# A change to a kernel

A Trainium2 kernel in Tile for eight cores. Each change is traced through the code before it is run; then its result is given, and at the end why.

## The reference

~~~python
import numpy as np
import jax
import jax.numpy as jnp
def _softmax(x, axis=-1):
    return jax.nn.softmax(x, axis=axis)
def _gelu(x):
    return jax.nn.gelu(x, approximate=True)
def _silu(x):
    return jax.nn.silu(x)
def _sigmoid(x):
    return jax.nn.sigmoid(x)
def _layernorm(x, axis=-1, eps=1e-5):
    m = jnp.mean(x, axis=axis, keepdims=True)
    v = jnp.var(x, axis=axis, keepdims=True)
    return (x - m) / jnp.sqrt(v + eps)
def _scatter_add(tgt, idx, src, axis=0):
    return tgt.at[idx].add(src)
def _segment_sum(src, seg, n):
    return jax.ops.segment_sum(src, seg, n)
kernel_name = 'mk_adj_resnorm_d2_adj_512_93d0dd'
def setup_float32(seed: int = 0):
    np.random.seed(seed)
    _w = jnp.asarray
    def _rec_inputs():
        import jax
        import jax.numpy as jnp
        _gk = jax.random.key(0)
        x = -0.0002928 + 1 * jax.random.normal(jax.random.fold_in(_gk, 1), (4096, 512), jnp.float32)
        _a = jax.random.bernoulli(jax.random.fold_in(_gk, 2), 0.00390625, (4096, 4096))
        _a = jnp.logical_or(_a, jnp.swapaxes(_a, -1, -2))
        _a = jnp.logical_or(_a, jnp.eye(4096, dtype=bool))
        _af = _a.astype(jnp.float32)
        _af = _af * jax.random.uniform(jax.random.fold_in(_gk, 3), (4096, 4096), jnp.float32, 0.05, 5.41998)
        adj = _af
        return x, adj
    x, adj = _rec_inputs()
    def _L0_gnn_setup():
        import jax, jax.numpy as jnp
        import numpy as np
        N = 8192
        D = 512
        EPS = 1e-12
        key = jax.random.key(0)
        k1, k2 = jax.random.split(key)
        cur = jax.random.normal(k1, (N, D), dtype=jnp.float32)
        incidence_m = jax.random.normal(k2, (N, N), dtype=jnp.float32)
        return {'cur': cur, 'incidence_m': incidence_m}
    _L0_gnn_all = _L0_gnn_setup()
    _L0_gnn_in = {k: v for k, v in _L0_gnn_all.items() if k in ()}
    del _L0_gnn_all
    def _L1_gnn_setup():
        import jax, jax.numpy as jnp
        import numpy as np
        N = 4096
        D_IN = 512
        D_OUT = 512
        key = jax.random.key(0)
        k1, k2, k3 = jax.random.split(key, 3)
        X = jax.random.normal(k1, (N, D_IN), dtype=jnp.float32)
        A = jax.random.uniform(k2, (N, N), dtype=jnp.float32)
        W = jax.random.normal(k3, (D_OUT, D_IN), dtype=jnp.float32) * (1.0 / np.sqrt(D_IN))
        return {'X': X, 'A': A, 'W': W}
    _L1_gnn_all = _L1_gnn_setup()
    _L1_gnn_in = {k: v for k, v in _L1_gnn_all.items() if k in ('W', )}
    del _L1_gnn_all
    return {
        "x": x,
        "adj": adj,
        "L1_gnn_W": _L1_gnn_in["W"],
    }
def reference_float32(x, adj, L1_gnn_W):
    import jax
    import jax.numpy as jnp
    def _L0_gnn_ref(cur, incidence_m):
        import jax, jax.numpy as jnp
        import numpy as np
        N = 8192
        D = 512
        EPS = 1e-12
        mask = incidence_m > 0
        head = jax.lax.stop_gradient(mask.astype(incidence_m.dtype))
        head = head / jnp.maximum(jnp.sqrt(jnp.sum(head * head, axis=-1, keepdims=True)), EPS)
        inc = incidence_m + head
        edge_fea = inc @ cur
        edge_degree = jnp.sum(inc, axis=-1, keepdims=True)
        return edge_fea / edge_degree
    def _L1_gnn_ref(X, A, W):
        import jax, jax.numpy as jnp
        import numpy as np
        N = 4096
        D_IN = 512
        D_OUT = 512
        A2 = A + jnp.eye(A.shape[0], dtype=A.dtype)
        dscale = jnp.diagonal(A2) ** (-0.5)
        temp = A2 @ X @ W.T
        A_norm = dscale[:, None] * A2 * dscale[None, :]
        return jax.nn.relu(A_norm @ temp)
    x = _layernorm(x + _L0_gnn_ref(x, adj), axis=-1)
    x = _layernorm(x + _L1_gnn_ref(x, adj, L1_gnn_W), axis=-1)
    return x
def setup_inputs():
    return {k: jnp.asarray(v).astype(jnp.bfloat16) for k, v in setup_float32(0).items()}
def reference(**inputs):
    out = reference_float32(**{k: v.astype(jnp.float32) for k, v in inputs.items()})
    return jax.tree.map(lambda v: v.astype(jnp.bfloat16), out)
~~~

## The kernel

This version passes the check below.

~~~python
import concourse.bass as bass
from concourse import mybir
from concourse.masks import make_identity
from concourse.replica_groups import get_cc_xor_peer_info
F32 = mybir.dt.float32
BF = mybir.dt.bfloat16
ALU = mybir.AluOpType
ACTF = mybir.ActivationFunctionType
ET = mybir.EngineType
P = 128
D = 512
N = 4096
M = 4
KT = 32
C = 8
GROUPS = [list(range(8))]
def input_shard_spec():
    return {"adj": (("core_a", "core_b", "hbm"), None)}
def kernel(tc, ins, outs):
    nc = tc.nc
    x, adj, w = ins["x"], ins["adj"], ins["L1_gnn_W"]
    out = outs[0]
    pid = nc.sync.partition_id()
    pidp = nc.gpsimd.partition_id()
    with (
        tc.sbuf_pool(name="const", bufs=1) as const,
        tc.sbuf_pool(name="big", bufs=1) as big,
        tc.sbuf_pool(name="incp", bufs=1) as incp,
        tc.sbuf_pool(name="work", bufs=2) as work,
        tc.sbuf_pool(name="small", bufs=4) as small,
        tc.psum_pool(name="ptr", bufs=2) as ptr,
        tc.psum_pool(name="pacc", bufs=4) as pacc,
        tc.psum_pool(name="pw", bufs=2) as pw,
    ):
        x_t = x[:, :].rearrange("(t p) d -> p t d", p=P)
        adjT = [big.tile([P, KT, P], BF, name=f"adjT{m}") for m in range(M)]
        x_sb = [big.tile([P, C, D], BF, name=f"x_sb{c}") for c in range(4)]
        g1 = [big.tile([P, 8, D], BF, name=f"g1_{m}") for m in range(M)]
        xown = const.tile([P, M, D], BF, name="xown")
        wT = const.tile([P, M, D], BF, name="wT")
        dblk = const.tile([P, M, P], BF, name="dblk")
        incT = [incp.tile([P, KT, P], BF, name=f"incT{m}", tag=f"inc{m}") for m in range(M)]
        row0 = incT[3][:].rearrange("p (c t) j -> p c (t j)", c=4)
        def load_T(m, parts=1):
            n = KT // parts
            for q in range(parts):
                nc.sync.dma_start_transpose(adjT[m][:, q * n:(q + 1) * n, :],
                                            adj[m * P:(m + 1) * P, q * n * P:(q + 1) * n * P])
        def load_x(h):
            nc.sync.dma_start(out=x_sb[h // 2][:, (h % 2) * 4:(h % 2) * 4 + 4, :], in_=x_t[:, h * 4:(h + 1) * 4, :])
        with tc.manual_schedule(engines={ET.SP}):
            for c in range(4):
                nc.sync.dma_start(out=row0[:, c, :], in_=adj[0:P, c * C * P:(c + 1) * C * P])
            load_T(1)
            for h in range(5):
                load_x(h)
            load_T(2)
            for h in range(5, 8):
                load_x(h)
            load_T(3)
            nc.sync.dma_start(out=xown[:], in_=x[bass.ds(pid * 512, 512), :].rearrange("(m p) d -> p m d", p=P))
            nc.sync.dma_start_transpose(wT[:], w[:, :])
            for m in range(M):
                nc.sync.dma_start(out=dblk[:, m, :], in_=adj[m * P:(m + 1) * P, bass.ds(pid * 512 + m * P, P)])
        ident = const.tile([P, P], BF, name="ident")
        make_identity(nc, ident[:])
        ones = const.tile([P, P], BF, name="ones")
        nc.vector.memset(ones[:], 1.0)
        wdum = const.tile([P, D], BF, name="wdum")
        nc.vector.memset(wdum[:], 1.0)
        ones32 = const.tile([P, 1], F32, name="ones32")
        nc.vector.memset(ones32[:], 1.0)
        epst = const.tile([P, 1], F32, name="epst")
        nc.vector.memset(epst[:], 1e-5)
        warm = const.tile([P, 1], F32, name="warm")
        nc.scalar.activation(out=warm[:], in_=epst[:], func=ACTF.Sqrt)
        x1own = [const.tile([P, D], BF, name=f"x1own{m}") for m in range(M)]
        town = [const.tile([P, D], BF, name=f"town{m}") for m in range(M)]
        x2own = [const.tile([P, D], BF, name=f"x2own{m}") for m in range(M)]
        rs_b = [const.tile([P, P], BF, name=f"rs_b{m}") for m in range(M)]
        rdeg = [const.tile([P, 1], F32, name=f"rdeg{m}") for m in range(M)]
        ds4 = const.tile([P, M], F32, name="ds4")
        rds4 = const.tile([P, M], F32, name="rds4")
        eps4 = const.tile([P, M], F32, name="eps4")
        ds_ = [ds4[:, m:m + 1] for m in range(M)]
        rds = [rds4[:, m:m + 1] for m in range(M)]
        eps2 = [eps4[:, m:m + 1] for m in range(M)]
        xs = [const.tile([P, D], F32, name=f"xs{m}") for m in range(M)]
        masks = [work.tile([P, KT, P], BF, name=f"mask{m}", tag="mask", bufs=2) for m in range(M)]
        pst = {}
        trs = {}
        def stats_dve(m):
            for h in range(2):
                sl = slice(h * 16, (h + 1) * 16)
                nc.vector.tensor_scalar(out=masks[m][:, sl, :], in0=adjT[m][:, sl, :], scalar1=0.0, scalar2=None,
                                        op0=ALU.is_gt)
        folded = {}
        def fold_mask(m):
            mf = work.tile([P, 16, P], BF, name="mf", tag="mf", bufs=1)
            nc.vector.tensor_tensor(out=mf[:], in0=masks[m][:, 0:16, :], in1=masks[m][:, 16:32, :], op=ALU.add)
            folded[m] = mf
        def cnt_pe(m, lo=0, hi=KT):
            if lo == 0:
                pst[m] = pw.tile([P, 1], F32, name="pc", tag="pw")
            pc = pst[m]
            src, n = (folded[m], 16) if m in folded else (masks[m], KT)
            for k in range(lo, min(hi, n)):
                nc.tensor.matmul(pc[:], lhsT=src[:, k, :], rhs=ones[:, 0:1], start=(k == 0), stop=(k == n - 1))
            if hi < KT:
                return
            s = small.tile([P, 1], F32, name="s")
            nc.scalar.activation(out=s[:], in_=pc[:], func=ACTF.Sqrt)
            nc.vector.tensor_scalar(out=s[:], in0=s[:], scalar1=1e-12, scalar2=None, op0=ALU.max)
            diag = small.tile([P, P], BF, name="diag")
            rs = small.tile([P, 1], F32, name="rs")
            nc.vector.reciprocal(out=rs[:], in_=s[:])
            nc.vector.tensor_scalar(out=diag[:], in0=ident[:], scalar1=rs[:], scalar2=None, op0=ALU.mult)
            cs = small.tile([P, 1], F32, name="cs")
            nc.scalar.copy(out=cs[:], in_=pc[:])
            pst[m] = (cs, rs, diag)
        def rs_pe(m):
            cs, rs, diag = pst[m]
            pb = pw.tile([P, P], F32, name="pb", tag="pw")
            nc.tensor.matmul(pb[:], lhsT=ones[:], rhs=diag[:], start=True, stop=True)
            nc.scalar.copy(out=rs_b[m][:], in_=pb[:])
        def asum_pool(m, part):
            if part == 0:
                trs[m] = work.tile([P, 16, P], F32, name="tr", tag="tr", bufs=1)
                nc.gpsimd.tensor_tensor(out=trs[m][:], in0=adjT[m][:, 0:16, :], in1=adjT[m][:, 16:32, :], op=ALU.add)
                return
            tr = trs[m]
            for h in ((8,), (4, 2))[part - 1]:
                nc.gpsimd.tensor_tensor(out=tr[:, 0:h, :], in0=tr[:, 0:h, :], in1=tr[:, h:2 * h, :], op=ALU.add)
            if part == 1:
                return
            trs[m] = small.tile([P, P], F32, name="trf")
            nc.gpsimd.tensor_tensor(out=trs[m][:], in0=tr[:, 0, :], in1=tr[:, 1, :], op=ALU.add)
        def asum_pe(m):
            cs, rs, diag = pst[m]
            pa = pw.tile([P, 1], F32, name="pa", tag="pw")
            nc.tensor.matmul(pa[:], lhsT=trs[m][:], rhs=ones32[:], start=True, stop=True)
            deg = small.tile([P, 1], F32, name="deg")
            nc.vector.scalar_tensor_tensor(out=deg[:], in0=cs[:], scalar=rs[:], in1=pa[:],
                                           op0=ALU.mult, op1=ALU.add)
            nc.vector.reciprocal(out=rdeg[m][:], in_=deg[:])
        def warm_pe(n):
            for _ in range(n):
                nc.tensor.matmul(accs0[3][:], lhsT=ones[:], rhs=wdum[:], start=True, stop=True)
        accs0 = [pacc.tile([P, D], F32, name=f"acc0_{m}", tag="acc") for m in range(M)]
        cnt4 = const.tile([P, 4], F32, name="cnt4")
        asum4 = const.tile([P, 4], F32, name="asum4")
        cnt0 = const.tile([P, 1], F32, name="cnt0")
        rs0 = const.tile([P, 1], F32, name="rs0")
        s0 = const.tile([P, 1], F32, name="s0")
        def count0(c):
            t2 = work.tile([P, C, P], BF, name="mtmp2", tag="mtmp2")
            nc.vector.tensor_scalar(out=t2[:].rearrange("p a b -> p (a b)"), in0=row0[:, c, :], scalar1=0.0,
                                    scalar2=0.0, op0=ALU.is_gt, op1=ALU.add, accum_out=cnt4[:, c:c + 1])
        def trans0(dst, src, c):
            pt = ptr.tile([P, C, P], BF, name="pt", tag="pt")
            for t in range(C):
                nc.tensor.transpose(pt[:, t, :], src[:, t * P:(t + 1) * P], ident[:])
            return lambda: nc.scalar.copy(out=dst[:, c * C:(c + 1) * C, :], in_=pt[:])
        def rs_0():
            nc.vector.tensor_reduce(out=cnt0[:], in_=cnt4[:], op=ALU.add, axis=mybir.AxisListType.X)
            nc.scalar.activation(out=s0[:], in_=cnt0[:], func=ACTF.Sqrt)
            nc.vector.tensor_scalar(out=s0[:], in0=s0[:], scalar1=1e-12, scalar2=None, op0=ALU.max)
            nc.vector.reciprocal(out=rs0[:], in_=s0[:])
        def inc0(c):
            t2 = work.tile([P, C * P], BF, name="n0", tag="mtmp2")
            nc.vector.tensor_scalar(out=t2[:], in0=row0[:, c, :], scalar1=0.0, scalar2=rs0[:],
                                    op0=ALU.is_gt, op1=ALU.mult)
            i0 = work.tile([P, C * P], BF, name="i0", tag="f", bufs=4)
            nc.vector.tensor_tensor(out=i0[:], in0=row0[:, c, :], in1=t2[:], op=ALU.add)
            return i0
        def rs_b0():
            diag = small.tile([P, P], BF, name="diag")
            nc.vector.tensor_scalar(out=diag[:], in0=ident[:], scalar1=rs0[:], scalar2=None, op0=ALU.mult)
            pst[0] = (cnt0, rs0, diag)
        def inc0T(c):
            sl = slice(c * C, (c + 1) * C)
            mk = work.tile([P, C, P], BF, name="mk", tag="f", bufs=4)
            nc.vector.tensor_scalar(out=mk[:], in0=adjT[0][:, sl, :], scalar1=0.0, scalar2=None, op0=ALU.is_gt)
            t2 = work.tile([P, C, P], BF, name="mtmp2", tag="mtmp2")
            nc.vector.tensor_tensor(out=t2[:], in0=mk[:], in1=rs_b[0][:].unsqueeze(1).broadcast_to([P, C, P]),
                                    op=ALU.mult)
            nc.vector.tensor_tensor(out=incT[0][:, sl, :], in0=adjT[0][:, sl, :], in1=t2[:], op=ALU.add)
        def asum0():
            for c in range(4):
                junk = work.tile([P, C * P], BF, name="j0", tag="mf", bufs=1)
                nc.scalar.activation(out=junk[:], in_=row0[:, c, :], func=ACTF.Copy, accum_out=asum4[:, c:c + 1])
        def deg0():
            a = small.tile([P, 1], F32, name="a0")
            nc.vector.tensor_reduce(out=a[:], in_=asum4[:], op=ALU.add, axis=mybir.AxisListType.X)
            deg = small.tile([P, 1], F32, name="deg")
            nc.vector.scalar_tensor_tensor(out=deg[:], in0=cnt0[:], scalar=rs0[:], in1=a[:],
                                           op0=ALU.mult, op1=ALU.add)
            nc.vector.reciprocal(out=rdeg[0][:], in_=deg[:])
        def make_inc(m, *cs):
            tmps = []
            for c in cs:
                t2 = work.tile([P, C, P], BF, name="mtmp2", tag="mtmp2")
                nc.vector.tensor_tensor(out=t2[:], in0=masks[m][:, c * C:(c + 1) * C, :],
                                        in1=rs_b[m][:].unsqueeze(1).broadcast_to([P, C, P]), op=ALU.mult)
                tmps.append(t2)
            for c, t2 in zip(cs, tmps):
                sl = slice(c * C, (c + 1) * C)
                nc.vector.tensor_tensor(out=incT[m][:, sl, :], in0=adjT[m][:, sl, :], in1=t2[:], op=ALU.add)
        def diag_add(m):
            blk = adjT[m][:, bass.ds(pidp * 4 + m, 1), :]
            nc.gpsimd.tensor_tensor(out=blk, in0=blk, in1=ident[:].unsqueeze(1), op=ALU.add)
        def diag_work():
            dg = const.tile([P, M], F32, name="dg")
            for m in range(M):
                junk = small.tile([P, P], F32, name="junkd", bufs=1)
                nc.vector.scalar_tensor_tensor(out=junk[:], in0=dblk[:, m, :], scalar=1.0, in1=ident[:],
                                               op0=ALU.mult, op1=ALU.mult, accum_out=dg[:, m:m + 1])
            nc.scalar.activation(out=rds4[:], in_=dg[:], func=ACTF.Sqrt, bias=1.0)
            nc.vector.tensor_scalar(out=eps4[:], in0=dg[:], scalar1=1.0, scalar2=1e-5, op0=ALU.add, op1=ALU.mult)
            nc.vector.reciprocal(out=ds4[:], in_=rds4[:])
        def bcast(cc, dst, src, slot):
            inc = cc.remote_dma_broadcast_einops(dst[:], src[:], remote_sem=slot, repeat="R p f -> S p R f")
            cc.wait_inc(slot, inc, acquire=[dst[:]])
        def mm0(m, *hs, ts=range(4)):
            for h in hs:
                for t in ts:
                    k = h * 4 + t
                    nc.tensor.matmul(accs0[m][:], lhsT=incT[m][:, k, :], rhs=x_sb[h // 2][:, k % C, :],
                                     start=(k == 0), stop=(k == KT - 1))
        ys = {}
        def post_y(m):
            y = work.tile([P, D], F32, name="y", tag="f", bufs=4)
            nc.vector.scalar_tensor_tensor(out=y[:], in0=accs0[m][:], scalar=rdeg[m][:], in1=xown[:, m, :],
                                           op0=ALU.mult, op1=ALU.add)
            ys[m] = y
        def post_bn(m):
            y = ys[m]
            st = small.tile([P, 6], F32, name="st")
            nc.vector.bn_stats(out=st[:], in_=y[:])
            mv = small.tile([P, 2], F32, name="mv")
            nc.vector.bn_aggr(out=mv[:], in_=st[:])
            sd = small.tile([P, 1], F32, name="sd")
            nc.scalar.activation(out=sd[:], in_=mv[:, 1:2], func=ACTF.Sqrt, bias=epst[:])
            ys[m] = (y, mv, sd)
        def post_b(cc, m):
            y, mv, sd = ys[m]
            rstd = small.tile([P, 1], F32, name="rstd")
            nc.vector.reciprocal(out=rstd[:], in_=sd[:])
            nb = small.tile([P, 1], F32, name="nb")
            nc.vector.tensor_scalar(out=nb[:], in0=mv[:, 0:1], scalar1=rstd[:], scalar2=-1.0,
                                    op0=ALU.mult, op1=ALU.mult)
            nc.scalar.activation(out=x1own[m][:], in_=y[:], func=ACTF.Identity, scale=rstd[:], bias=nb[:])
            bcast(cc, g1[m], x1own[m], cc.sems[m])
        def make_xs(m):
            nc.scalar.activation(out=xs[m][:], in_=x1own[m][:], func=ACTF.Copy, scale=rds[m])
        with tc.manual_schedule(engines={ET.PE, ET.Pool, ET.DVE, ET.Activation}):
            warm_pe(4)
            ev = []
            for c in range(2):
                count0(c)
                trans0(adjT[0], row0[:, c, :], c)()
            for c in range(2, 4):
                count0(c)
                ev.append(trans0(adjT[0], row0[:, c, :], c))
            rs_0()
            for e in ev:
                e()
            warm_pe(5)
            i0 = inc0(0)
            trans0(incT[0], i0, 0)()
            i0 = inc0(1)
            warm_pe(1)
            trans0(incT[0], i0, 1)()
            warm_pe(2)
            stats_dve(1)
            asum_pool(1, 0)
            asum_pool(1, 1)
            asum_pool(1, 2)
            rs_b0()
            cnt_pe(1)
            mm0(0, 0)
            rs_pe(0)
            rs_pe(1)
            mm0(0, 1)
            make_inc(1, 0)
            mm0(0, 2)
            make_inc(1, 1)
            asum0()
            inc0T(2)
            make_inc(1, 2)
            inc0T(3)
            mm0(1, 0, 1)
            mm0(0, 3)
            mm0(1, 2, 3)
            mm0(0, 4)
            mm0(1, 4)
            stats_dve(2)
            fold_mask(2)
            asum_pool(2, 0)
            asum_pool(2, 1)
            asum_pool(2, 2)
            make_inc(1, 3)
            mm0(0, 5)
            mm0(1, 5, ts=range(0, 1))
            cnt_pe(2)
            mm0(1, 5, ts=range(1, 4))
            mm0(0, 6, ts=range(0, 2))
            rs_pe(2)
            make_inc(2, 0, 1)
            asum_pool(3, 0)
            for m in range(M):
                nc.gpsimd.tensor_copy(out=g1[m][:, 0, 0:1], in_=adjT[m][:, KT - 1, 0:1])
            nc.gpsimd.tensor_copy(out=g1[0][:, 1, 0:1], in_=wT[:, 0, 0:1])
            with tc.collective(replica_groups=GROUPS, shared_outs=[g[:] for g in g1], sems=4) as cc:
                mm0(0, 6, ts=range(2, 4))
                asum_pe(1)
                mm0(0, 7)
                stats_dve(3)
                fold_mask(3)
                mm0(1, 6, 7)
                make_inc(2, 2)
                mm0(2, 0, 1)
                mm0(2, 2, ts=range(0, 2))
                cnt_pe(3)
                mm0(2, 2, ts=range(2, 4))
                make_inc(2, 3)
                mm0(2, 3)
                rs_pe(3)
                mm0(2, 4)
                make_inc(3, 0)
                deg0()
                post_y(0)
                post_bn(0)
                make_inc(3, 1)
                asum_pool(3, 1)
                asum_pool(3, 2)
                post_b(cc, 0)
                for m in range(3):
                    diag_add(m)
                make_inc(3, 2)
                post_y(1)
                post_bn(1)
                mm0(2, 5)
                asum_pe(2)
                make_inc(3, 3)
                post_b(cc, 1)
                mm0(2, 6, 7)
                diag_add(3)
                post_y(2)
                post_bn(2)
                post_b(cc, 2)
                diag_work()
                mm0(3, 0, 1, 2, 3, 4, 5)
                asum_pe(3)
                mm0(3, 6, 7)
                post_y(3)
                post_bn(3)
                post_b(cc, 3)
                for m in range(M):
                    make_xs(m)
        with tc.manual_schedule(engines={ET.PE, ET.Pool}):
            g2 = [incp.tile([P, 8, D], BF, name=f"g2_{m}", tag=f"inc{m}") for m in range(M)]
            wst = {}
            def unitT(acc, m, gg):
                for r in range(8):
                    for db in range(4):
                        nc.tensor.matmul(acc[:, db * P:(db + 1) * P], lhsT=g1[gg][:, r, db * P:(db + 1) * P],
                                         rhs=adjT[m][:, r * 4 + gg, :],
                                         start=(gg == 0 and r == 0 and db == 0),
                                         stop=(gg == 3 and r == 7 and db == 3))
            def w_a(m, acc):
                uT = work.tile([P, M, P], BF, name="uT")
                nc.scalar.copy(out=uT[:].rearrange("p a b -> p (a b)"), in_=acc[:])
                wst[m] = uT
            def w_c(cc, m):
                uT = wst[m]
                pt2 = pw.tile([P, D], F32, name="pt2", tag="pw")
                for q in range(M):
                    nc.tensor.matmul(pt2[:], lhsT=uT[:, q, :], rhs=wT[:, q, :], start=(q == 0), stop=(q == M - 1))
                nc.scalar.activation(out=town[m][:], in_=pt2[:], func=ACTF.Copy, scale=ds_[m])
                bcast(cc, g2[m], town[m], cc.sems[m])
            def unit(acc, g, m, gg):
                for r in range(8):
                    nc.tensor.matmul(acc[:], lhsT=adjT[m][:, r * 4 + gg, :], rhs=g[gg][:, r, :],
                                     start=(gg == 0 and r == 0), stop=(gg == 3 and r == 7))
            g3 = [big.tile([P, C, D], BF, name=f"x_sb{c}") for c in range(4)]
            out_t = out[:, :].rearrange("(r m p) d -> p m r d", m=M, p=P)
            def gather(cc, m, groups):
                for arm in tc.SwitchCoreId([ET.Pool], n=128):
                    rank = arm.logical % 8
                    if rank == 0:
                        if m == 0:
                            cc.wait_entry_barrier(synchronizes=[g3[m][:]])
                        for lo, hi, pieces in groups:
                            total = 0
                            for r in range(lo, hi):
                                peer = get_cc_xor_peer_info(arm.logical + r, r, node_id_4=arm.node_id_4)
                                total += bin(peer.peer_dma_mask).count("1")
                            for slot, c0, c1 in pieces:
                                cc.wait_inc(slot, total, acquire=[g3[m][:, lo:hi, c0:c1]])
                    else:
                        peer = get_cc_xor_peer_info(arm.logical, rank, node_id_4=arm.node_id_4)
                        (mine,) = [pieces for lo, hi, pieces in groups if lo <= rank < hi]
                        for slot, c0, c1 in mine:
                            cc.remote_dma(g3[m][:, rank, c0:c1], x2own[m][:, c0:c1], remote_sem=slot,
                                          pid=peer.peer_pid, routing_id=peer.peer_routing_id,
                                          dma_engine_mask=peer.peer_dma_mask)
            def final(cc, m, accs, cuts, groups):
                n = len(accs)
                v = work.tile([P, D], F32, name="v", tag="f", bufs=4)
                st = small.tile([P, 3, 6], F32, name="stf")
                for q, (acc, c0, c1) in enumerate(accs):
                    nc.vector.scalar_tensor_tensor(out=v[:, c0:c1], in0=acc[:, 0:c1 - c0], scalar=0.0,
                                                   in1=xs[m][:, c0:c1], op0=ALU.max, op1=ALU.add)
                    nc.vector.bn_stats(out=st[:, q, :], in_=v[:, c0:c1])
                mv = small.tile([P, 2], F32, name="mv")
                nc.vector.bn_aggr(out=mv[:], in_=st[:, 0:n, :])
                sd = small.tile([P, 1], F32, name="sd")
                nc.scalar.activation(out=sd[:], in_=mv[:, 1:2], func=ACTF.Sqrt, bias=eps2[m])
                rstd = small.tile([P, 1], F32, name="rstd")
                nc.vector.reciprocal(out=rstd[:], in_=sd[:])
                for c0, c1 in cuts:
                    nc.vector.tensor_scalar(out=x2own[m][:, c0:c1], in0=v[:, c0:c1], scalar1=mv[:, 0:1],
                                            scalar2=rstd[:], op0=ALU.subtract, op1=ALU.mult)
                gather(cc, m, groups)
                with tc.If(pid == 0):
                    nc.sync.dma_start(out=out_t[:, m, 0, :], in_=x2own[m][:])
                    for lo, hi, pieces in groups:
                        for _, c0, c1 in pieces:
                            nc.sync.dma_start(out=out_t[:, m, lo:hi, c0:c1], in_=g3[m][:, lo:hi, c0:c1])
            def newacc():
                return pacc.tile([P, D], F32, name="acc", tag="acc")
            with tc.collective(replica_groups=GROUPS, shared_outs=[g[:] for g in g2], sems=4) as cc:
                a0, a1 = newacc(), newacc()
                for gg in range(3):
                    unitT(a0, 0, gg)
                    unitT(a1, 1, gg)
                unitT(a0, 0, 3)
                w_a(0, a0)
                unitT(a1, 1, 3)
                w_a(1, a1)
                w_c(cc, 0)
                a2 = newacc()
                unitT(a2, 2, 0)
                w_c(cc, 1)
                for gg in range(1, 4):
                    unitT(a2, 2, gg)
                w_a(2, a2)
                a3 = newacc()
                unitT(a3, 3, 0)
                w_c(cc, 2)
                for gg in range(1, 4):
                    unitT(a3, 3, gg)
                w_a(3, a3)
                b0 = newacc()
                unit(b0, g2, 0, 0)
                w_c(cc, 3)
                unit(b0, g2, 0, 1)
            with tc.collective(replica_groups=GROUPS, shared_outs=[g[:] for g in g3], sems=6) as cc:
                sems = cc.sems
                b1 = newacc()
                unit(b0, g2, 0, 2)
                for gg in range(3):
                    unit(b1, g2, 1, gg)
                unit(b0, g2, 0, 3)
                final(cc, 0, [(b0, 0, D)], [(0, D)], [(1, 8, [(sems[0], 0, D)])])
                unit(b1, g2, 1, 3)
                final(cc, 1, [(b1, 0, D)], [(0, D)], [(1, 8, [(sems[1], 0, D)])])
                b2 = newacc()
                for gg in range(4):
                    unit(b2, g2, 2, gg)
                final(cc, 2, [(b2, 0, D)], [(0, D)], [(1, 8, [(sems[2], 0, D)])])
                parts = [(newacc(), 0, 256), (newacc(), 256, 448), (newacc(), 448, 512)]
                for acc, c0, c1 in parts:
                    for k in range(KT):
                        gg, r = k // 8, k % 8
                        nc.tensor.matmul(acc[:, 0:c1 - c0], lhsT=adjT[3][:, r * 4 + gg, :],
                                         rhs=g2[gg][:, r, c0:c1], start=(k == 0), stop=(k == KT - 1))
                final(cc, 3, parts, [(0, 256), (256, D)],
                      [(1, 4, [(sems[3], 0, D)]), (4, 8, [(sems[4], 0, 256), (sems[5], 256, D)])])
~~~

## The check

Each version is built for the chip and then run in the instruction-level simulator with its race detector on. The run must end, and the outputs must be finite and agree with the reference within bounds. A version can fail by a data race, a semaphore race, a deadlock, NaN or inf, wrong values, a read of memory that it has not written, or a refusal by the build. The simulator fills memory that was never written with NaN and refuses most reads of bytes that still belong to an earlier tile. Tile gives a tile its slot at its first write; tiles of one tag take their slots in the order in which the code first writes them, while other ready work may be reordered; a deadlock over slots is found when the kernel is built.

## Change 1, to the kernel above

~~~diff
--- before.py
+++ after.py
@@ -456,7 +456,7 @@
                 unit(b0, g2, 0, 0)
                 w_c(cc, 3)
                 unit(b0, g2, 0, 1)
-            with tc.collective(replica_groups=GROUPS, shared_outs=[g[:] for g in g3], sems=6) as cc:
+            with tc.collective(replica_groups=GROUPS, shared_outs=[g[:] for g in g3], sems=10) as cc:
                 sems = cc.sems
                 b1 = newacc()
                 unit(b0, g2, 0, 2)
@@ -477,4 +477,4 @@
                         nc.tensor.matmul(acc[:, 0:c1 - c0], lhsT=adjT[3][:, r * 4 + gg, :],
                                          rhs=g2[gg][:, r, c0:c1], start=(k == 0), stop=(k == KT - 1))
                 final(cc, 3, parts, [(0, 256), (256, D)],
-                      [(1, 4, [(sems[3], 0, D)]), (4, 8, [(sems[4], 0, 256), (sems[5], 256, D)])])
+                      [(r, r+1, [(sems[2+r], 0, D)]) for r in range(1,8)])
~~~

### Trace

1. The diff, hunk by hunk.
   - Hunk 1: the third collective asks for `sems=10` instead of `sems=6`. No tile, pool or bank is touched.
   - Hunk 2: the groups for `final(cc, 3, ...)` become seven entries `(r, r+1, [(sems[2+r], 0, D)])`, r = 1..7. Before there were three pieces: `(1, 4)` full width on `sems[3]`, and `(4, 8)` in two halves on `sems[4]` and `sems[5]`. The cuts `[(0, 256), (256, D)]` and `parts` stay.

2. Does any semaphore index run out of range or serve two purposes? r = 1 gives `sems[3]`, r = 4 gives `sems[6]`, r = 7 gives `sems[9]`. The earlier calls use `sems[0]`, `sems[1]`, `sems[2]`. The used set is 0..9, exactly ten, each once. The comprehension reads `sems`, bound by `sems = cc.sems` inside this collective; its own `r` does not leak. Closed on indices.

3. Does the chip have room? The three collectives ask for 4, 4 and 10, at most 18 if none is reused. The Trainium skill gives 256 hardware semaphores per NeuronCore, and Tile uses 27 for its logical processors. The runtime's reservations and any builder cap on `sems` are not in the printed lines. On what is printed, four more semaphores do not exhaust the space.

4. Sender arms, by hand, for m = 3. The line `(mine,) = [pieces for lo, hi, pieces in groups if lo <= rank < hi]` needs exactly one match.
   - rank 1: only (1, 2) matches, slot `sems[3]`.
   - rank 4: only (4, 5), slot `sems[6]`.
   - rank 7: only (7, 8), slot `sems[9]`.
   The one-element unpacking works in each. Each core issues one `cc.remote_dma(g3[3][:, rank, 0:512], x2own[3][:, 0:512], ...)`. Ranks 4 to 7 formerly issued two.

5. Is the source complete when the whole row is sent? `x2own[3]` is written by two `tensor_scalar` instructions, on 0:256 and 256:512. Both stand before `gather(cc, m, groups)`, and the send reads 0:512, so it depends on both through Tile's read-after-write tracking. Ranks 4..7 merely lose the early start of the first half. The three `scalar_tensor_tensor` pieces 0:256, 256:448, 448:512 fill all of `v` first. Nothing unwritten is sent.

6. Receiver arm, rank 0. For each group `total = 0` is reset, then the loop `for r in range(lo, hi)` has one trip.
   - First group: r = 1, peer from `get_cc_xor_peer_info(arm.logical + 1, 1, ...)`, total is the popcount of that mask; wait on `sems[3]`.
   - Middle: r = 4, total from peer 4, wait on `sems[6]`.
   - Last: r = 7, wait on `sems[9]`.
   Sender r passes `dma_engine_mask=peer.peer_dma_mask`, computed from `arm.logical` and `rank`; the receiver computes it from base + r and r, the same arguments. Since rank 0 is the multiple of eight, the counts agree.

7. Can a wait be met by other increments? With several senders on one slot the target was the sum over all of them. Now each slot has one sender and one DMA, and the wait asks for its full count. The Trainium skill warns that two DMAs in flight on one semaphore can fill each other's count; one semaphore per in-flight transfer is the arrangement it asks for. No semaphore race appears.

8. Could the seven ordered Pool waits block one another? Each arrival is independent of the others: the data a sender waits for is its own `x2own[3]`. Arrivals in any order leave counts standing until Pool reaches them. Rank 0 sends nothing in this gather, so no cycle forms.

9. Coverage of the output. `out_t[:, 3, 0, :]` comes from core 0's own tile. The loop then issues seven DMAs, `out_t[:, 3, r:r+1, 0:512]` from `g3[3][:, r:r+1, 0:512]`, shape [128, 1, 512] on both sides. Rows 1..7 are each written once, and each `acquire` names the same slice that the DMA reads. The former three DMAs covered the same bytes. Row ownership is unchanged: index r in `"(r m p) d -> p m r d"`.

10. Entry of remote writes. `wait_entry_barrier` still runs at m == 0 on rank 0, and `g3[3]` is in `shared_outs`. The destinations for m = 3 are the same slots 1..7 of `g3[3]`, later than the gathers for m = 0..2 in Pool order. How the collective publishes readiness to peers is not printed, but the footprint of remote writes is unaltered.

11. Weighing. No index, count, coverage or data dependency breaks. The riskiest new access is the store of `g3[3][:, r:r+1, 0:512]` after a single peer's count; `cc.wait_inc(slot, total, acquire=[g3[m][:, lo:hi, c0:c1]])` closes it with the matching total. The residual doubt is an unseen builder cap on `sems`. The forecast is that the version passes.

Verdict before the run: it passes the check (chance of passing: 86 in 100).

### Result

The version passed the check.

## Why change 1 passed

A near version gave wrong values:

~~~text
AssertionError: relative error 3.343005e-01 > 2e-2
assert 0.3343004536604765 < 0.02
~~~

From that version to this one:

~~~diff
--- before.py
+++ after.py
@@ -478,3 +478,3 @@
                                          rhs=g2[gg][:, r, c0:c1], start=(k == 0), stop=(k == KT - 1))
                 final(cc, 3, parts, [(0, 256), (256, D)],
-                      [(r, r+1, [(sems[2+r], 0, 256)]) for r in range(1,8)])
+                      [(r, r+1, [(sems[2+r], 0, D)]) for r in range(1,8)])
~~~

The riskiest point is whether the seven new groups still carry all 512 columns of each peer's row. Each entry `(r, r+1, [(sems[2+r], 0, D)])` feeds three places: the send `cc.remote_dma(g3[m][:, rank, c0:c1], x2own[m][:, c0:c1], ...)`, the `acquire=[g3[m][:, lo:hi, c0:c1]]`, and the store `out_t[:, m, lo:hi, c0:c1]`. The bound `D` keeps all three full width.

The near version had `256` there. For m = 3 the columns 256 to 511 of rows 1..7 were then neither sent nor stored, though `x2own[3]` held them. Row 0 stayed whole through its own store. That omits 7/8 × 1/4 × 1/2 = 7/64 of `out`. If the omitted part reads as zero and the error is a norm ratio, about sqrt(7/64) = 0.331 is expected, likely the source of the printed 0.334.

The rule comes from the code: nothing else writes those bytes of `out`.

Synchronisation holds because `sems[3]` to `sems[9]` serve one sender and one transfer each, and `sems=10` supplies them. The declared count, the popcount of that peer's mask, holds core 0's store of that row through `acquire`.

On a chip. No chip run of this version is shown, and a pass in the simulator leaves that open.

The trace in hindsight. The forecast was right. Step 9 decided it: rows 1..7 are each stored once at full width; steps 4 and 5 cover the sends and their source.

Step 8 is false in "seven ordered Pool waits" and "until Pool reaches them": `cc.wait_inc` by default executes nothing and holds no engine; later accesses to the `acquire` slices, here the stores, wait. Its absence of a cycle stands.

The pass settles step 3's open cap on `sems` for this build. Steps 3 and 10 left unseen lines open: the builder's cap and how readiness reaches peers.

To carry over. When a gather is regrouped per peer, check that the row and column ranges of its pieces together still cover every part of the output, and that each piece's semaphore index exists and has the matching sender's count.
